# A change to a kernel

A Trainium2 kernel in raw Bass. Each change is traced through the code before it is run; then its result is given, and at the end why.

## The inputs

The reference program's inputs, by name, type and shape:

~~~text
x: float32 [2, 256, 512]
ctx_4096: float32 [2, 512, 512]
g_xattn: float32 [2]
g_ffn: float32 [2]
L0_xattn_Wq: float32 [512, 4096]
L0_xattn_Wk: float32 [512, 1024]
L0_xattn_Wv: float32 [512, 1024]
L0_xattn_Wo: float32 [4096, 512]
L0_xattn_q_norm_w: float32 [128]
L0_xattn_k_norm_w: float32 [128]
L0_ffn_gate_w: float32 [512, 8]
L0_ffn_up_w: float32 [512, 1024]
L0_ffn_down_w: float32 [1024, 512]
L0_ffn_fc1_w: float32 [512, 256]
L0_ffn_fc2_w: float32 [256, 512]
L0_ffn_expert_w: float32 [256, 256]
L0_ffn_ln_gamma: float32 [512]
L0_ffn_ln_beta: float32 [512]
L1_xattn_Wq: float32 [512, 512]
L1_xattn_Wk: float32 [512, 128]
L1_xattn_Wv: float32 [512, 128]
L1_xattn_Wo: float32 [512, 512]
L1_ffn_w_gate: float32 [256, 512]
L1_ffn_s_wgate: float32 [256]
L1_ffn_w_up: float32 [256, 512]
L1_ffn_s_wup: float32 [256]
L1_ffn_w_down: float32 [512, 256]
L1_ffn_s_wdown: float32 [512]
L1_ffn_inv_gate: float32 [512]
L1_ffn_inv_up: float32 [512]
L1_ffn_inv_inter: float32 [256]
~~~

## The kernel

This version passes the check below. Parts that the changes do not touch are left out, as marked.

~~~python
from contextlib import ExitStack
import concourse.bass as bass
from concourse import mybir
fp32 = mybir.dt.float32
f32r = mybir.dt.float32r
bf16 = mybir.dt.bfloat16
ALU = mybir.AluOpType
ACT = mybir.ActivationFunctionType
AX = mybir.AxisListType
P = 128
B, SQ, SC, HID = 2, 256, 512, 512
ROWS = B * SQ
# ... lines 13 to 45 left out
def attn0(nc, S, ctx, A):
    sb, sem = S.sb_in(ctx), S.sem_in(ctx)
# ... lines 48 to 72 left out
    negmax, rsum = sb("negmax", [P, 16], fp32), sb("rsum", [P, 16], fp32)
# ... lines 74 to 87 left out
    at = {name: i for i, name in enumerate(order)}
# ... lines 89 to 96 left out
    pe_s, s_max, s_exp, r_inv = sem("pe_s"), sem("s_max"), sem("s_exp"), sem("r_inv")
# ... lines 98 to 100 left out
    def turns(eng, turn, last):
        with eng.Fori(0, LAST) as g:
            turn(g)
        last()
    with nc.Block() as block:
        @block.sync
        def _(sp):
# ... lines 108 to 113 left out
            def turn(g):
# ... lines 115 to 125 left out
            turns(sp, turn, last)
        @block.gpsimd
        def _(pool):
            def split(hi, lo, stage, arrived, g, done):
                pool.wait_ge(arrived, 16 * g + 16)
                zero = S.zero[:].unsqueeze(1).to_broadcast(list(stage.shape))
# ... lines 132 to 164 left out
            def turn(g):
# ... lines 166 to 185 left out
            turns(pool, turn, last)
        @block.scalar
        def _(act):
# ... lines 189 to 192 left out
            def split_inputs():
# ... lines 194 to 196 left out
                for t, tile in enumerate(LATENT_TILES):
# ... lines 198 to 200 left out
                for i, tile in enumerate(CTX_TILES):
# ... lines 202 to 242 left out
            def exp(g, m):
                act.wait_ge(s_max, 16 * g + m + 1)
                if m >= NP:
                    act.wait_ge(pe_t, TC * g + at["p", CH * (m // 2 - 1) - 1] + 1)
                act.activation(probs[:, m % NP, :], score[m % 2][:, 0:SKV], ACT.Exp, bias=negmax[:, m:m + 1],
# ... lines 248 to 269 left out
            def turn(g):
# ... lines 271 to 290 left out
            turns(act, turn, last)
        @block.vector
        def _(dve):
            def split_inputs():
# ... lines 295 to 300 left out
                for t, tile in enumerate(LATENT_TILES):
# ... lines 302 to 309 left out
                for i, tile in enumerate(CTX_TILES):
# ... lines 311 to 327 left out
            def normalise(g, it):
                (rows, n), a = item(it), GRP * it
                dve.wait_ge(rn_done, NIT * g + it + 1)
                dve.tensor_tensor(rows, rows, rn[:, a:a + n].unsqueeze(2).to_broadcast([P, n, D0]),
# ... lines 332 to 356 left out
            def maximum(g, m):
                dve.wait_ge(pe_s, 16 * g + m + 1)
                dve.tensor_reduce(negmax[:, m:m + 1], score[m % 2][:, 0:SKV], AX.X, ALU.max,
                                  negate=True).then_inc(s_max, 1)
# ... lines 361 to 390 left out
            def turn(g):
# ... lines 392 to 417 left out
            turns(dve, turn, last)
        @block.tensor
        def _(pe):
# ... lines 421 to 442 left out
            def transposes(g, name, ins):
# ... lines 444 to 446 left out
                for n, block_in in enumerate(ins):
# ... lines 448 to 456 left out
            def transpose_factors(g, h):
                pe.wait_ge(r_inv, GRP * g + h + 1)
                transposes(g, ("r", h), [rsum[:, 4 * h + n:4 * h + n + 1].to_broadcast([P, P]) for n in range(4)])
            def scores(g, u):
                h, b = u // 2, u % 2
                if b == 0 and h:
                    pe.wait_ge(t_lo, TC * g + at["q", h] + 1)
                if h == 0:
                    pe.wait_ge(t_lo, TC * g + at["k", 1 + b] + 1)
                for m in (2 * u, 2 * u + 1):
                    if u:
                        pe.wait_ge(s_exp, 16 * g + m - 1)
                    q = slice(b * SQ + (m % 2) * P, b * SQ + (m % 2 + 1) * P)
                    for k0, n in ((0, 512), (512, 256)):
                        keys = slice(b * SKV + k0, b * SKV + k0 + n)
                        i = mm3(pe, score[m % 2][:, k0:k0 + n], (qTH[:, h, q], qTL[:, h, q]),
                                (kTH[:, keys], kTL[:, keys]), True, True)
                    i.then_inc(pe_s, 1)
# ... lines 475 to 491 left out
            def attend(g):
                for u in range(U):
# ... lines 494 to 499 left out
                    if u + 1 < U:
                        scores(g, u + 1)
# ... lines 502 to 514 left out
            def output(g, t):
# ... lines 516 to 520 left out
                rows = slice(t * P, (t + 1) * P)
                for h in range(GRP):
                    i = mm3(pe, obank[t % 2][:], (oTH[:, h, rows], oTL[:, h, rows]),
                            (woH[:, h, :], woL[:, h, :]), h == 0, h == GRP - 1)
                i.then_inc(pe_wo, 1)
            def turn(g):
# ... lines 527 to 533 left out
                for t in range(RT):
                    if t < 3:
                        transpose_k(g + 1, t)
                    if t == 2:
                        scores(g + 1, 0)
                    output(g, t)
            def output_heads(t, heads):
                rows = slice(t * P, (t + 1) * P)
                for h in heads:
                    i = mm3(pe, pbank[t], (oTH[:, h, rows], oTL[:, h, rows]),
# ... lines 544 to 576 left out
            scores(0, 0)
            turns(pe, turn, last)
def ffn0(nc, S, ctx, A):
    sb, sem, ps = S.sb_in(ctx), S.sem_in(ctx), S.psum_in(ctx)
# ... lines 581 to 607 left out
    bank = [ps(f"f_bank{i}", [P, 512], fp32) for i in range(8)]
# ... lines 609 to 620 left out
    tiles = [slice(i * NI // 4, (i + 1) * NI // 4) for i in range(4)]
# ... lines 622 to 627 left out
    number = {c[0]: i for i, c in enumerate(chunks)}
# ... lines 629 to 643 left out
    with nc.Block() as block:
# ... lines 645 to 683 left out
        def _(pool):
# ... lines 685 to 688 left out
            for c, (_, _, hi, lo) in enumerate(chunks):
# ... lines 690 to 844 left out
        def _(pe):
# ... lines 846 to 911 left out
            for t in range(RT):
                rows = slice(t * P, (t + 1) * P)
                for k in range(NI):
# ... lines 915 to 918 left out
                    i = mm3(pe, bank[t][:], (hTH[:, k, rows], hTL[:, k, rows]), (downH[:, k, :], downL[:, k, :]),
# ... lines 920 to 923 left out
                for k in range(NL):
                    i = mm3(pe, bank[4 + t][:], (expTH[:, k, rows], expTL[:, k, rows]), (fc2H[:, k, :], fc2L[:, k, :]),
# ... lines 926 to 944 left out
class Ffn1:
    def __init__(self, nc, S, ctx, A, free):
        sb, sem = S.sb_in(ctx), S.sem_in(ctx)
# ... lines 948 to 973 left out
    def loads(self, sp):
        A, S = self.A, self.S
        for half, src in enumerate((A.w_gateT, A.w_upT)):
# ... lines 977 to 982 left out
    def fold(self, pool):
        zero = self.S.zero[:].to_broadcast([P, 2 * INT1])
        pool.wait_ge(self.vec_in, 6 * 16)
        pool.tensor_tensor(self.s_down[:], self.s_down[:], self.S.tanh_g[:, 3:4].to_broadcast([P, HID]),
# ... lines 987 to 989 left out
        for n, (stage, scales, hi, lo) in enumerate(self.w_pieces()):
# ... lines 991 to 1007 left out
    def vector(self, dve, add_out, x_add):
# ... lines 1009 to 1020 left out
        def largest(rows, scale, inv, step, base):
            dve.tensor_reduce(scale, rows, AX.X, ALU.max, apply_absolute_value=True).then_inc(step, 1)
# ... lines 1023 to 1051 left out
    def gpsimd(self, pool):
# ... lines 1053 to 1056 left out
        def weights(t):
            pool.wait_ge(self.xb_done, t + 1)
            for i, w in enumerate((self.inv_gate, self.inv_up)):
# ... lines 1060 to 1071 left out
        def silu(t):
            act.wait_ge(self.pe_gu, 2 * t + 2)
            act.activation(self.silu[:, t, :], free.obank[t % 2][:, 0:INT1], ACT.Silu,
                           scale=self.scale[:, t, 0:1]).then_inc(self.silu_done, 1)
        def scale_inter(t):
            act.wait_ge(self.q2_step, 3 * t + 3)
            act.activation(self.q2[:, t, :], self.q2[:, t, :], ACT.Copy, bias=ROUND,
                           scale=self.inv2[:, t:t + 1]).then_inc(self.scaled2, 1)
        def copy_qT(t):
            for i in range(2):
                act.wait_ge(self.pe_qT, 2 * t + i + 1)
                act.activation(free.qT[:, i, :, t * P:(t + 1) * P], free.score[i][:].rearrange("p (k n) -> p k n", k=KT),
                               ACT.Copy, bias=-ROUND).then_inc(self.qT_done, 1)
        def copy_q2T(t):
            act.wait_ge(self.pe_q2T, t + 1)
            act.activation(self.q2T[:, :, t * P:(t + 1) * P], free.score[t % 2][:, 0:INT1].rearrange("p (k n) -> p k n", n=P),
                           ACT.Copy, bias=-ROUND).then_inc(self.q2T_done, 1)
        self.stagger(((silu, 3), (scale_x, 2), (copy_q2T, 4), (copy_qT, 2), (scale_inter, 3)))
    def tensor(self, pe):
        S, free = self.S, self.free
        def transpose_q(t):
            pe.wait_ge(self.q_done, t + 1)
            for i in range(2):
                if t:
                    pe.wait_ge(self.qT_done, 2 * t - 1 + i)
                if t >= 2 and i == t % 2:
                    pe.wait_ge(self.q2T_done, t - 1)
                for k in range(KT):
                    x = pe.transpose(free.score[i][:, k * P:(k + 1) * P], free.q[:, t, i, k * P:(k + 1) * P], S.ident[:])
                x.then_inc(self.pe_qT, 1)
        def gate_up(t):
            if t >= 2:
                pe.wait_ge(self.silu_done, t - 1)
                pe.wait_ge(self.up_done, t - 1)
            for i in range(2):
                pe.wait_ge(self.qT_done, 2 * t + i + 1)
                cols = slice(i * INT1, (i + 1) * INT1)
                for k in range(KT):
                    for w in (self.wguH, self.wguL):
                        x = pe.matmul(free.obank[t % 2][:, cols], free.qT[:, i, k, t * P:(t + 1) * P], w[:, k, cols],
                                      start=k == 0 and w is self.wguH, stop=k == KT - 1 and w is self.wguL)
                x.then_inc(self.pe_gu, 1)
        def transpose_q2(t):
            pe.wait_ge(self.q2_done, t + 1)
            pe.wait_ge(self.qT_done, 2 * min(t + 2, RT))
            if t >= 2:
                pe.wait_ge(self.q2T_done, t - 1)
            for k in range(INT1 // P):
                x = pe.transpose(free.score[t % 2][:, k * P:(k + 1) * P], self.q2[:, t, k * P:(k + 1) * P], S.ident[:])
            x.then_inc(self.pe_q2T, 1)
        def down(t):
            pe.wait_ge(self.q2T_done, t + 1)
            for k in range(INT1 // P):
                for w in (self.wdnH, self.wdnL):
                    x = pe.matmul(free.halves[t], self.q2T[:, k, t * P:(t + 1) * P], w[:, k, :],
                                  start=k == 0 and w is self.wdnH, stop=k == INT1 // P - 1 and w is self.wdnL)
            x.then_inc(self.pe_down, 1)
        pe.wait_ge(self.w_lo, len(self.w_pieces()))
        self.stagger(((transpose_q2, 4), (transpose_q, 2), (down, 4), (gate_up, 2)))
def attn1(nc, S, ctx, A):
    sb, sem, ps = S.sb_in(ctx), S.sem_in(ctx), S.psum_in(ctx)
    SCT = SC // P
    qS_home = sb("a_qS_home", [P, 2, GRP, ROWS], f32r)
    wo = sb("a_wo", [P, KT, HID], fp32)
    oT, o_rows = sb("a_oT", [P, KT, ROWS], fp32), sb("a_o_rows", [P, RT, HID], fp32)
    qS, kS, v_rows = S.qS, S.kS, S.v_rows
    VW = 32
    vcol = sb("a_vcol", [P, 2, 2, B * SCT, VW], fp32)
    NX = 4
    expo = sb("a_exp", [P, NX, 2, 2, 2, SQ], fp32)
    ident_r = sb("a_ident_r", [P, P], f32r)
    o_quad, o_inv = sb("a_o_quad", [P, 2, SQ], fp32), sb("a_o_inv", [P, 2, 2, GRP], fp32)
    NB = 3
    negmax = sb("a_negmax", [P, 16], f32r)
    score = [ps(f"a_score{i}", [P, 512], fp32) for i in range(NB)]
    scoreT = [ps(f"a_scoreT{i}", [P, 1024], fp32) for i in range(2)]
    obank = ps("a_obank", [P, 512], fp32)
    halves = [scoreT[i // 2][:, (i % 2) * 512:(i % 2 + 1) * 512] for i in range(4)]
    wo_in = sem("a_wo_in")
    zeroed, ones_set = sem("a_zeroed"), sem("a_ones_set")
# ... lines 1152 to 1157 stand in the diff
    TURNS = KVH // 2
    NV = B * GRP
    NM = NV * TURNS
    NW = NM // 2
    STACK = 16 * 16
    half_rows = [slice(0, P // 2), slice(P // 2, P)]
    def unit(m):
        return m // NV, m % NV // GRP, m % GRP
    free = Shared()
    free.q, free.qT = expo[:].rearrange("p m h s k n -> p m (h s k n)")[:, 0:2, :].rearrange(
        "p m (t i n) -> p (m t) i n", t=2, i=2), qS
    free.score, free.obank, free.halves = score, [obank, score[2]], halves
    free.wguH, free.wguL = (m[:].rearrange("p k n -> p (k n)")[:, 0:KT * 2 * INT1]
                            .rearrange("p (k n) -> p k n", k=KT) for m in (S.kvH, S.kvL))
    ffn = Ffn1(nc, S, ctx, A, free)
    with nc.Block() as block:
        @block.sync
        def _(sp):
            wo_v = A.wo1.rearrange("(i s p r) n -> s p r i n", s=2, p=2, r=P // 4)
            for s in range(2):
                for pair in range(2):
                    at = 64 * pair + 32 * s
                    sp.dma_start(wo[at:at + 32, :, :], wo_v[s, pair]).then_inc(wo_in, 16)
            def load_q(i, s):
                for n in range(4):
                    heads = S.q_dram[n // 2].rearrange("(h d) n -> d h n", d=D1)
                    at, g = 64 * s + D1 * n, 2 * i + s
                    sp.dma_start(f32(qS[at:at + D1, i % 2, :, :]), heads[:, g * GRP:(g + 1) * GRP, :]).then_inc(stack_in[i % 2], 16)
            for stored in S.q_out:
                sp.wait_ge(stored, 64)
            for i in range(1, TURNS):
                if i >= 2:
                    sp.wait_ge(pe_sT, 2 * NV * (i - 1))
                for s in range(2):
                    S.load_k(sp, i, s)
                    load_q(i, s)
                if i == 1:
                    ffn.loads(sp)
            ffn.sync(sp)
        @block.gpsimd
        def _(pool):
            pool.memset(vcol[:], 0.0).then_inc(zeroed, 1)
            pool.wait_ge(zeroed, 1)
            pool.memset(vcol[:, :, :, :, D1:D1 + 1], 1.0).then_inc(ones_set, 1)
            ffn.fold(pool)
            ffn.gpsimd(pool)
        @block.scalar
        def _(act):
            def exp(m, h):
                act.wait_ge(pe_sT, 2 * m + h + 1)
                if m >= NX and h == 0:
                    act.wait_ge(pe_pv, (m - NX) // 2 + 1)
                act.activation(expo[:, m % NX, h].rearrange("p s k q -> p (s k q)"), scoreT[h][:], ACT.Exp).then_inc(s_exp, 1)
            def copy_o(w):
# ... lines 1212 to 1221 stand in the diff
                act.activation(oT[:, :, t * P:(t + 1) * P], score[t % 2][:].rearrange("p (k n) -> p k n", k=KT),
                               ACT.Copy).then_inc(oT_done, 1)
            ffn.scalar(act)
        @block.vector
        def _(dve):
            dve.tensor_copy(ident_r[:], S.ident[:]).then_inc(ident_set, 1)
            def windows(i):
# ... lines 1229 to 1236 stand in the diff
            def finish(w):
                i, b, pair = w // 4, w % 4 // 2, w % 2
                heads = obank[:, SQ:2 * SQ].rearrange("p (t c d) -> p t c d", t=2, c=GRP)
                cols = slice(i * P + pair * 64, i * P + pair * 64 + 64)
                dve.wait_ge(pe_oT, w + 1)
                dve.reciprocal(o_inv[:, w % 2], heads[:, :, :, D1]).then_inc(o_step, 1)
                dve.wait_ge(o_step, 2 * w + 1)
                dve.tensor_tensor(o_rows[:, 2 * b:2 * b + 2, cols].rearrange("p t (c d) -> p t c d", d=D1), heads[:, :, :, 0:D1],
# ... lines 1245 to 1256 stand in the diff
                    windows(m // NV + 1)
            finish(NW - 2)
            finish(NW - 1)
            def add_out(t):
                dve.wait_ge(pe_wo, t + 1)
                dve.scalar_tensor_tensor(S.X[:, t, :], halves[t], S.tanh_g[:, 1:2], S.X[:, t, :],
                                         ALU.mult, ALU.add).then_inc(x_add, 1)
            ffn.vector(dve, add_out, x_add)
        @block.tensor
        def _(pe):
            def scores(m, t):
                i, b, j = unit(m)
                if t == 0 and m % NV == 0:
                    pe.wait_ge(stack_in[i % 2], STACK * (i // 2 + 1))
                if t == 0 and m == GRP:
                    pe.wait_ge(S.late_in[0], STACK // 2)
                q = b * SQ + t * P
                for s, rows in enumerate(half_rows):
                    e = 4 * m + 2 * t + s
                    if e >= NB:
                        pe.wait_ge(s_max, e - NB + 1)
                    pe.matmul(score[e % NB][:], qS[rows, i % 2, j, q:q + P], kS[rows, i % 2, b * SC:(b + 1) * SC],
                              start=True, stop=True).then_inc(pe_s, 1)
            def scores_T(m, h):
                i, b, j = unit(m)
                if m:
                    pe.wait_ge(s_exp, 2 * (m - 1) + h + 1)
                for k in range(2):
                    key = b * SC + (2 * h + k) * P
# ... lines 1286 to 1299 stand in the diff
                    pe.wait_ge(win, 2 * i + 2)
                    if w:
                        pe.wait_ge(o_step, 2 * w)
                pe.wait_ge(s_exp, 2 * (2 * w + 1) + h + 1)
                for k in range(2):
                    for c in range(GRP):
                        s, m = c // 2, 2 * w + c % 2
                        x = pe.matmul(obank[VW * c:VW * (c + 1), 0:SQ], vcol[:, i % 2, s, b * SCT + 2 * h + k, :],
                                      expo[:, m % NX, h, s, k, :], start=h == 0 and k == 0, stop=h == 1 and k == 1)
                if h == 1:
                    x.then_inc(pe_pv, 1)
            def transpose_o(w):
                pe.wait_ge(o_copied, w + 1)
                for t in range(2):
                    x = pe.transpose(obank[:, SQ + t * P:SQ + (t + 1) * P], o_quad[:, w % 2, t * P:(t + 1) * P], S.ident[:])
                x.then_inc(pe_oT, 1)
            for t in range(2):
                scores(0, t)
            pe.wait_ge(ident_set, 1)
# ... lines 1319 to 1332 stand in the diff
            pe.wait_ge(o_step, 2 * NW)
            for t in range(RT):
                if t >= 2:
                    pe.wait_ge(oT_done, t - 1)
                for k in range(KT):
                    x = pe.transpose(score[t % 2][:, k * P:(k + 1) * P], o_rows[:, t, k * P:(k + 1) * P], S.ident[:])
                x.then_inc(pe_t, 1)
            pe.wait_ge(wo_in, 64)
            for t in range(RT):
                pe.wait_ge(oT_done, t + 1)
                for k in range(KT):
                    x = pe.matmul(halves[t], oT[:, k, t * P:(t + 1) * P], wo[:, k, :], start=k == 0, stop=k == KT - 1)
                x.then_inc(pe_wo, 1)
            ffn.tensor(pe)
def flamingo(nc, A):
    outer = ExitStack()
    S = Shared()
    with outer:
        S.sb_in = lambda c: lambda name, shape, dt: c.enter_context(nc.sbuf_tensor(name, shape, dt))
        S.psum_in = lambda c: lambda name, shape, dt: c.enter_context(nc.psum_tensor(name, shape, dt))
        S.sem_in = lambda c: lambda name: outer.enter_context(nc.semaphore(name))
        sb, sem = S.sb_in(outer), S.sem_in(outer)
        S.X = sb("x_rows", [P, RT, HID], fp32)
        S.ident = sb("ident", [P, P], fp32)
        S.neg_half = sb("neg_half", [P, 8], fp32)
        S.zero = sb("zero", [P, 1], fp32)
        S.tanh_g = sb("tanh_g", [P, 4], fp32)
        S.wqk = sb("wqk", [P, 1], fp32)
        S.kvH, S.kvL = sb("kvT_hi", [P, KT, NKT * P], f32r), sb("kvT_lo", [P, KT, NKT * P], f32r)
        with ExitStack() as stages:
            ssb = S.sb_in(stages)
            S.wqo_stage = ssb("wqo_stage", [P, KT, GRP * D0], fp32)
            S.wkv_stage = ssb("wkv_stage", [P, KT, 2 * D0], fp32)
            S.wq_in, S.wkv_in, S.wo_in = sem("wq_in"), sem("wkv_in"), sem("wo_in")
            wq_v = A.wq0.rearrange("(t p) n -> p t n", p=P)
            wkv_v = A.wkv0.rearrange("(t p) n -> p t n", p=P)
            wo_v = A.wo0.rearrange("(h p) n -> p h n", p=P)
            S.load_wq = lambda sp, g: sp.dma_start(S.wqo_stage[:], wq_v[:, :, bass.ds(g * GRP * D0, GRP * D0)]).then_inc(S.wq_in, 16)
            S.load_wkv = lambda sp, g: sp.dma_start(S.wkv_stage[:], wkv_v[:, :, bass.ds(g * 2 * D0, 2 * D0)]).then_inc(S.wkv_in, 16)
            S.load_wo = lambda sp, g: sp.dma_start(S.wqo_stage[:], wo_v[:, bass.ds(g * GRP, GRP), :]).then_inc(S.wo_in, 16)
            S.wkvH, S.wkvL = ssb("wkvH", [P, KT, 2 * D0], f32r), ssb("wkvL", [P, KT, 2 * D0], f32r)
            S.wkv1_in, S.wkv1_split, S.wq1_in = sem("wkv1_in"), sem("wkv1_split"), sem("wq1_in")
            S.wq_split = sem("wq_split")
            with ExitStack() as queries:
                S.wqH, S.wqL = (S.sb_in(queries)(f"wq{part}", [P, KT, GRP * D0], f32r) for part in "HL")
                with ExitStack() as c:
                    attn0(nc, S, c, A)
            S.part = [ssb(f"part{i}", [P, 2, 512], f32r) for i in range(2)]
            S.v_rows, S.kS = ssb("v_rows", [P, B * (SC // P), KV1], fp32), ssb("kS", [P, 2, B * SC], f32r)
            S.mv1, S.rstd1 = ssb("mv1", [P, RT, 2], fp32), ssb("rstd1", [P, RT], fp32)
            S.k_dram = nc.dram_tensor("k_scratch", (2, KV1, B * SC), fp32, kind="Internal").ap()
            S.k_out, S.rstd1_step, S.stack_in = sem("k_out"), sem("rstd1_step"), [sem(f"stack_in{i}") for i in range(2)]
            S.q_dram = nc.dram_tensor("q_scratch", (2, HEADS * D1, ROWS), fp32, kind="Internal").ap()
            S.q_out, S.late_in = [sem(f"q_out{i}") for i in range(KT)], [sem(f"late_in{i}") for i in range(2)]
            def load_k(sp, i, s):
                for n in range(4):
                    at, g = 64 * s + D1 * n, 2 * i + s
                    sp.dma_start(f32(S.kS[at:at + D1, i % 2, :]),
                                 S.k_dram[n % 2, g * D1:(g + 1) * D1, :]).then_inc(S.stack_in[i % 2], 16)
            S.load_k = load_k
            for phase in (ffn0, attn1):
                with ExitStack() as c:
                    phase(nc, S, c, A)
_DIRECT = {'x': 'x', 'g_xattn': 'g_xattn', 'g_ffn': 'g_ffn', 'L0_xattn_Wq': 'wq0', 'L0_xattn_Wo': 'wo0',
           'L0_xattn_q_norm_w': 'q_norm_w', 'L0_xattn_k_norm_w': 'k_norm_w', 'L0_ffn_gate_w': 'gate_w',
           'L0_ffn_up_w': 'up_w', 'L0_ffn_down_w': 'down_w', 'L0_ffn_fc1_w': 'fc1_w', 'L0_ffn_fc2_w': 'fc2_w',
           'L0_ffn_expert_w': 'expert_w', 'L0_ffn_ln_gamma': 'ln_gamma', 'L0_ffn_ln_beta': 'ln_beta',
           'L1_xattn_Wq': 'wq1', 'L1_xattn_Wo': 'wo1', 'L1_ffn_s_wgate': 's_wgate', 'L1_ffn_s_wup': 's_wup',
           'L1_ffn_s_wdown': 's_wdown', 'L1_ffn_inv_gate': 'inv_gate', 'L1_ffn_inv_up': 'inv_up',
           'L1_ffn_inv_inter': 'inv_inter'}
def kernel(**inputs):
    import numpy as _np
    import concourse.bacc as _bacc
    from concourse import mybir as _mybir
    from concourse.bass_utils import run_bass_kernel_spmd as _run
    a = {name: _np.asarray(v) for name, v in inputs.items()}
    laid = {short: a[name] for name, short in _DIRECT.items()}
    laid['ctxT'] = a['ctx_4096'].transpose(0, 2, 1)
    laid['wkv0'] = _np.concatenate([a['L0_xattn_Wk'].reshape(HID, KVH, D0), a['L0_xattn_Wv'].reshape(HID, KVH, D0)],
                                   axis=2).reshape(HID, 2 * KVH * D0)
# ... lines 1413 to 1425 left out
~~~

## The check

Each version is built for the chip and then run in the instruction-level simulator with its race detector on. The run must end, and the outputs must be finite and agree with the reference within bounds. A version can fail by a data race, a semaphore race, a deadlock, NaN or inf, wrong values, a read of memory that it has not written, or a refusal by the build. The simulator fills memory that was never written with NaN and refuses most reads of bytes that still belong to an earlier tile.

## Change 1, to the kernel above

~~~diff
--- before.py
+++ after.py
@@ -1152,6 +1152,7 @@
     stack_in = S.stack_in
     win = sem("a_win")
     pe_s, s_max, ident_set = sem("a_pe_s"), sem("a_s_max"), sem("a_ident_set")
+    pe_own = sem("a_pe_own")
     pe_sT, s_exp, pe_pv = (sem(f"a_{n}") for n in ("pe_sT", "s_exp", "pe_pv"))
     o_copied, pe_oT, o_step = sem("a_o_copied"), sem("a_pe_oT"), sem("a_o_step")
     pe_t, oT_done, pe_wo, x_add = sem("a_pe_t"), sem("a_oT_done"), sem("a_pe_wo"), sem("a_x_add")
@@ -1212,10 +1213,11 @@
                 act.wait_ge(pe_pv, w + 1)
                 act.activation(o_quad[:, w % 2, :], obank[:, 0:SQ], ACT.Copy).then_inc(o_copied, 1)
             for m in range(NM):
+                if m % 2 == 0 and m >= 4:
+                    copy_o((m - 4) // 2)
                 exp(m, 0)
-                if m % 2 == 1 and m >= 3:
-                    copy_o((m - 3) // 2)
                 exp(m, 1)
+            copy_o(NW - 2)
             copy_o(NW - 1)
             for t in range(RT):
                 act.wait_ge(pe_t, t + 1)
@@ -1229,8 +1231,8 @@
                 for s in range(2):
                     g = 2 * i + s
                     dve.tensor_copy(vcol[:, i % 2, s, :, 0:D1], v_rows[:, :, g * D1:(g + 1) * D1]).then_inc(win, 1)
-            def maxima(m):
-                for e in range(4 * m, 4 * m + 4):
+            def maxima(m, t):
+                for e in range(4 * m + 2 * t, 4 * m + 2 * t + 2):
                     dve.wait_ge(pe_s, e + 1)
                     dve.tensor_reduce(negmax[:, e % 16:e % 16 + 1], score[e % NB][:], AX.X, ALU.max,
                                       negate=True).then_inc(s_max, 1)
@@ -1245,12 +1247,15 @@
                                   o_inv[:, w % 2].unsqueeze(3).to_broadcast([P, 2, GRP, D1]), ALU.mult).then_inc(o_step, 1)
             dve.wait_ge(ones_set, 1)
             windows(0)
-            maxima(0)
+            for t in range(2):
+                maxima(0, t)
             for m in range(NM):
+                if m + 1 < NM:
+                    maxima(m + 1, 0)
                 if m % 2 == 0 and m >= 4:
                     finish((m - 4) // 2)
                 if m + 1 < NM:
-                    maxima(m + 1)
+                    maxima(m + 1, 1)
                 if m % NV == 1 and m // NV + 1 < TURNS:
                     if m // NV:
                         dve.wait_ge(pe_pv, 4 * (m // NV))
@@ -1286,14 +1291,20 @@
                     for s, rows in enumerate(half_rows):
                         pe.matmul(scoreT[h][:, 512 * s + k * SQ:512 * s + (k + 1) * SQ], kS[rows, i % 2, key:key + P],
                                   qS[rows, i % 2, j, b * SQ:(b + 1) * SQ], start=k == 0, stop=False)
-                pe.wait_ge(s_max, 4 * m + 4)
+            def add_maxima(m, h, own):
+                if own:
+                    pe.wait_ge(s_max, 4 * m + 4)
+                else:
+                    pe.wait_ge(pe_own, 2 * m + h + 1)
                 for t in range(2):
-                    for s in range(2):
-                        c = (4 * m + 2 * t + s) % 16
-                        x = pe.matmul(scoreT[h][:, 512 * s:512 * (s + 1)].rearrange("p (k q) -> p k q", k=2)[:, :, t * P:(t + 1) * P],
-                                      negmax[:, c:c + 1].to_broadcast([P, P]),
-                                      ident_r[:].unsqueeze(1).to_broadcast([P, 2, P]), start=False, stop=t == 1)
-                x.then_inc(pe_sT, 1)
+                    for r, rows in enumerate(half_rows):
+                        s = r if own else 1 - r
+                        c, q = (4 * m + 2 * t + s) % 16, t * P + r * P // 2
+                        x = pe.matmul(scoreT[h][:, 512 * s:512 * (s + 1)].rearrange("p (k q) -> p k q", k=2)[:, :, q:q + P // 2],
+                                      negmax[rows, c:c + 1].to_broadcast([P // 2, P]),
+                                      ident_r[rows, r * P // 2:(r + 1) * P // 2].unsqueeze(1).to_broadcast([P // 2, 2, P // 2]),
+                                      start=False, stop=t == 1 and not own)
+                x.then_inc(pe_own if own else pe_sT, 1)
             def times_v(w, h):
                 i, b = w // 4, w % 4 // 2
                 if h == 0:
@@ -1319,14 +1330,18 @@
             for m in range(NM):
                 if m + 1 < NM:
                     scores(m + 1, 0)
-                scores_T(m, 0)
+                for h in range(2):
+                    scores_T(m, h)
+                for own in (True, False):
+                    for h in range(2):
+                        add_maxima(m, h, own)
+                if m % 2 == 0 and m >= 4:
+                    transpose_o((m - 4) // 2)
+                if m + 1 < NM:
+                    scores(m + 1, 1)
                 if m >= 2:
                     times_v((m - 2) // 2, m % 2)
-                if m + 1 < NM:
-                    scores(m + 1, 1)
-                scores_T(m, 1)
-                if m % 2 == 1 and m >= 3:
-                    transpose_o((m - 3) // 2)
+            transpose_o(NW - 2)
             for h in range(2):
                 times_v(NW - 1, h)
             transpose_o(NW - 1)
~~~

### Trace

1. Hunks in order.
- Semaphore `pe_own` is added.
- ACT: `copy_o` moves to before `exp(m, 0)` at even m >= 4, and `copy_o(NW - 2)` is added after the loop.
- DVE: `maxima` takes a tile t, two e per call, with `finish` between the halves.
- PE: the body that adds the maxima becomes `add_maxima(m, h, own)`, split into 64-row halves. It touches both `scoreT`, `negmax`, `ident_r`, `pe_own` and `pe_sT`.
- PE loop: both `scores_T`, four `add_maxima`, `transpose_o`, `scores(m+1, 1)`, `times_v`; `transpose_o(NW - 2)` is added after it.

2. Sizes. `cols` with `i * P` over 512 columns gives 4 turns; `w // 4` and `w % 4 // 2` give 8 units a turn. So GRP = 4, NV = 8, NM = 32, NW = 16.

3. Does the split still add every maximum once? For r, the product is `negmax[rows, c]` against the identity block `ident_r[rows, r*64:(r+1)*64]`. The result at column q is negmax of partition 64r + q, put at `t*P + 64r + q`. With own, bank s = r gets query half r; otherwise bank s = 1 - r gets half r. Bank 0 thus gets half 0 (own) and half 1 (not own); bank 1 the reverse. Over t = 0, 1 and both k, all 512 columns receive one addition. For m = 5, t = 1, s = 1 the column is (20+3)%16 = 7, which is where `maxima(5, 1)` puts e = 23. The arithmetic holds.

4. Are the operands legal? Stationary is [64, 128] with step 0, moving is [64, 2, 64], and output is [128, 2, 64] inside one 2 KiB bank. Start partitions 0 and 64 match between `negmax` and `ident_r`, and both are f32r. The 64-row form is what `scores_T` uses. `ident_r` is written before `ident_set`, awaited before the loop.

5. Do two row tiles meet in one PSUM bank? The Trainium skill's PSUM page says that writes from different row tiles into one bank × quadrant collide and that software must order them. `scores_T` writes bank s from rows s; own writes bank r from rows r, so the tile is unchanged. Not-own writes bank 1 - r from rows r, a different tile. It is preceded by `pe.wait_ge(pe_own, 2 * m + h + 1)`. For m = 0 the own calls bring `pe_own` to 1 and 2; not-own h = 0 awaits 1, h = 1 awaits 2. The increment sits on the last own matmul (t = 1, r = 1), and the TensorE page states that matmuls complete in program order, so the r = 0 writes are covered too. Value 1 can only come from h = 0's own call. No gap here.

6. And the next unit: `scores_T(m+1, h)` writes bank s from rows s after not-own wrote it from rows 1 - s. Its `pe.wait_ge(s_exp, 2 * (m - 1) + h + 1)`, taken at m+1, needs exp(m, h), which awaited `pe_sT` 2m+h+1. That closes it and also the ACT read.

7. Does accumulation survive? start at k = 0 clears a bank's bits; k = 1 overwrites its own columns and sets bits. Own and not-own then add over set bits. Between them only `scoreT[1 - h]`, other banks, is started. stop falls on t = 1 of not-own for both banks, before `pe_sT`. exp(m, 0) may read `scoreT[0]` while not-own h = 1 writes `scoreT[1]`: distinct banks.

8. Are `negmax` values present and not overwritten? Own awaits `s_max` 4m+4, so all four of unit m exist; not-own follows in the same queue. Column c is rewritten by unit m+4, whose reduce awaits `pe_s` from scores(m+4, ·), issued after add_maxima(m) and completing after it. Good.

9. `obank` order. The pair `times_v(w, 0)`, `times_v(w, 1)` is one accumulation group in a bank that the transposes also write; a transpose between them could clear bits. Order: m = 2 tv(0,0); m = 3 tv(0,1); m = 4 tr(0), tv(1,0); m = 5 tv(1,1); m = 30 tr(13), tv(14,0); m = 31 tv(14,1); then tr(14), tv(15,0), tv(15,1), tr(15). No transpose falls inside a pair, and each w occurs once.

10. Readers of `obank`. tr(w) awaits `o_copied` w+1, so ACT has left the bank. tv(w+1, 0) awaits `o_step` 2(w+1), so DVE's finish(w) has left it. copy_o(w+1) awaits `pe_pv`, after that. `o_quad[w % 2]` is rewritten by copy_o(w+2), after tv(w+2) and so after finish(w+1) and tr(w). No overlap of engines is left.

11. Deadlock, m = 4. PE scores(5, 0), e = 20, 21, awaits `s_max` 18 and 19; DVE reached 20 at its m = 3. scores_T(4) awaits `s_exp` 7 and 8, exp(3, ·), which need only `pe_sT` 8. Own awaits `s_max` 20: met. tr(0) awaits `o_copied` 1: ACT runs copy_o(0) after exp(3, 1), needing `pe_pv` 1 from PE m = 3. DVE does maxima(5, 0) on scores(5, 0), then finish(0) on tr(0). scores(5, 1) awaits `s_max` 20 and 21: e = 20 is in maxima(5, 0), before finish. tv(1, 0) awaits `o_step` 2 from finish(0). Then maxima(5, 1) follows. No cycle.

12. m = 5 and 6: exp(4, 0) awaits `pe_sT` 9 and `pe_pv` 1; tv(1, 1) gives `pe_pv` 2; ACT copy_o(1) precedes exp(6, 0), which needs 2. tr(1) at m = 6 needs copy_o(1), behind exp(5, 1), whose `pe_sT` 12 came at m = 5. The pattern repeats.

13. Windows: at DVE m = 9 `pe_pv` 4 comes from tv(3, 1) at PE m = 9, after scores(10, 1), which needs `s_max` 40 and 41; maxima(10, 0) precedes. m = 17 is alike with `pe_pv` 8. No cycle.

14. Tail: copy_o(14) follows exp(31, 1) with `pe_pv` 15 done at m = 31; tr(14); finish(14) gives `o_step` 30 for tv(15, 0); tv(15, 1), copy_o(15), tr(15), finish(15) give 32, which PE awaits.

15. Reloads: SP at i = 2 awaits `pe_sT` 16, add_maxima(7, 1, False), after all reads of slot 0 by units 0 to 7. `score` bank reuse keeps its `s_max` wait, and `s_max` still rises in e order. `expo` reuse keeps the `pe_pv` wait.

16. One more semaphore: the total against the limit is not visible, as many declarations are left out.

17. Weighing: nothing fails on the printed lines. The riskiest new access is the not-own matmul writing a bank last written by the other row tile, closed by `pe.wait_ge(pe_own, 2 * m + h + 1)`. What remains is the unseen semaphore total. The forecast is a pass.

Verdict before the run: it passes the check (chance of passing: 88 in 100).

### Result

The version passed the check. It also gave the right result on a Trainium2 chip.

## Why change 1 passed

A near version failed with a data race:

~~~text
PsumBankConflict: PSUM bank conflict (core 0): PE WRITE(a_scoreT0) and the earlier PE WRITE(a_scoreT0) both use PSUM bank 4, partitions 0-31, and nothing orders them: the earlier instruction is PE instruction #5376 and engine PE is only synchronized with PE instructions through #5368. PSUM collision: two Tensor Engine matmuls from different row tiles (stationary operands at SBUF partitions 64 and 0, tiling mode 64x128) write the same PSUM bank quadrant (partitions 0-127 and 0-127) without ordering. The PE array runs different row tiles of one tiling mode concurrently; on trn2 this is NRT error 1004 (PSUM_COLLISION) at 4 or more fp32 columns per matmul and silently wrong sums at 1-2 columns.
[cut]
~~~

From that version to this one (the hunks that bear on the fault; 3 others are left out):

~~~diff
--- before.py
+++ after.py
@@ -1153,4 +1153,5 @@
     win = sem("a_win")
     pe_s, s_max, ident_set = sem("a_pe_s"), sem("a_s_max"), sem("a_ident_set")
+    pe_own = sem("a_pe_own")
     pe_sT, s_exp, pe_pv = (sem(f"a_{n}") for n in ("pe_sT", "s_exp", "pe_pv"))
     o_copied, pe_oT, o_step = sem("a_o_copied"), sem("a_pe_oT"), sem("a_o_step")
@@ -1287,15 +1292,18 @@
                         pe.matmul(scoreT[h][:, 512 * s + k * SQ:512 * s + (k + 1) * SQ], kS[rows, i % 2, key:key + P],
                                   qS[rows, i % 2, j, b * SQ:(b + 1) * SQ], start=k == 0, stop=False)
-                pe.wait_ge(s_max, 4 * m + 4)
+            def add_maxima(m, h, own):
+                if own:
+                    pe.wait_ge(s_max, 4 * m + 4)
+                else:
+                    pe.wait_ge(pe_own, 2 * m + h + 1)
                 for t in range(2):
-                    for turn in range(2):
-                        for r, rows in enumerate(half_rows):
-                            s = (turn + r) % 2
-                            c, q = (4 * m + 2 * t + s) % 16, t * P + r * P // 2
-                            x = pe.matmul(scoreT[h][:, 512 * s:512 * (s + 1)].rearrange("p (k q) -> p k q", k=2)[:, :, q:q + P // 2],
-                                          negmax[rows, c:c + 1].to_broadcast([P // 2, P]),
-                                          ident_r[rows, r * P // 2:(r + 1) * P // 2].unsqueeze(1).to_broadcast([P // 2, 2, P // 2]),
-                                          start=False, stop=t == 1 and turn == 1)
-                x.then_inc(pe_sT, 1)
+                    for r, rows in enumerate(half_rows):
+                        s = r if own else 1 - r
+                        c, q = (4 * m + 2 * t + s) % 16, t * P + r * P // 2
+                        x = pe.matmul(scoreT[h][:, 512 * s:512 * (s + 1)].rearrange("p (k q) -> p k q", k=2)[:, :, q:q + P // 2],
+                                      negmax[rows, c:c + 1].to_broadcast([P // 2, P]),
+                                      ident_r[rows, r * P // 2:(r + 1) * P // 2].unsqueeze(1).to_broadcast([P // 2, 2, P // 2]),
+                                      start=False, stop=t == 1 and not own)
+                x.then_inc(pe_own if own else pe_sT, 1)
             def times_v(w, h):
                 i, b = w // 4, w % 4 // 2
@@ -1323,12 +1331,16 @@
                 if m + 1 < NM:
                     scores(m + 1, 0)
-                scores_T(m, 0)
+                for h in range(2):
+                    scores_T(m, h)
+                for own in (True, False):
+                    for h in range(2):
+                        add_maxima(m, h, own)
+                if m % 2 == 0 and m >= 4:
+                    transpose_o((m - 4) // 2)
+                if m + 1 < NM:
+                    scores(m + 1, 1)
                 if m >= 2:
                     times_v((m - 2) // 2, m % 2)
-                if m + 1 < NM:
-                    scores(m + 1, 1)
-                scores_T(m, 1)
-                if m % 2 == 1 and m >= 3:
-                    transpose_o((m - 3) // 2)
+            transpose_o(NW - 2)
             for h in range(2):
                 times_v(NW - 1, h)
~~~

The easiest place to break is the not-own half of `add_maxima`. With `s = r if own else 1 - r`, it writes each `scoreT` bank from the opposite 64 rows to those used by `scores_T` and the own half. The Trainium skill's PSUM page says that software must order writes from different row tiles into one bank × quadrant.

The line that orders them is `pe.wait_ge(pe_own, 2 * m + h + 1)`. The increment sits on the last own matmul, and the TensorE page says that matmuls complete in order, so all earlier writes to those banks are covered. The next unit's switch back is covered by the `s_exp` wait in `scores_T`, through `exp` and `pe_sT`.

The near version used `s = (turn + r) % 2` in one loop with no wait between `turn` 0 and `turn` 1. At `turn` 1 each row half writes the bank of `scoreT[h]` that the other half wrote at `turn` 0. The message names that kind of pair: two PE writes to `a_scoreT0`, bank 4, stationary operands at partitions 64 and 0; the earlier of them is PE instruction #5376, and PE is synchronized only through #5368. The earlier write is likely a `turn` 0 addition or a `scores_T` matmul; the message does not say which. The rule comes from the PSUM page, and the message agrees.

The trace in hindsight. The forecast was right. Step 5 decided it: it found the change of row tile inside one bank and closed it with the `pe_own` wait, and step 6 closed the change back at the next unit. Recounted: 4 turns, 32 units, `s_max` 18 and 19 for e = 20 and 21, `pe_pv` 4 at m = 9, and `o_step` 30 before `times_v(15, 0)` all agree with the code. Step 16 left the semaphore total open because declarations are left out; the build that passed settles it.

To carry over. When a matmul accumulation is split over 64-row halves, list for each PSUM bank which row half writes it, in order. At each switch of half, find a semaphore wait or an explicit drain that covers the last write from the other half, since issue order on TensorE does not order different row tiles of one tiling mode.
